# A change to a kernel

A Trainium2 kernel in raw Bass. Each change is traced through the code before it is run; then its result is given, and at the end why.

## The inputs

From the reference program:

~~~python
kernel_name = 'mk_prb_d1_jaxref_r8_79e585'
~~~

The reference program's inputs, by name, type and shape:

~~~text
L0_attn_X: float32 [2, 1024, 128]
L0_attn_Wq: float32 [16, 128, 128]
L0_attn_bq: float32 [16, 128]
L0_attn_Wk: float32 [16, 128, 128]
L0_attn_bk: float32 [16, 128]
L0_attn_Wv: float32 [16, 128, 64]
L0_attn_bv: float32 [16, 64]
L0_attn_Wo: float32 [1024, 128]
L0_attn_bo: float32 [128]
L0_attn_gamma: float32 [128]
L0_attn_beta: float32 [128]
L0_attn_lam: float32 []
L0_ffn_alpha: float32 []
L0_ffn_w_gate: float32 [128, 8]
L0_ffn_b_gate: float32 [8]
L0_ffn_W1m: float32 [128, 512]
L0_ffn_b1m: float32 [512]
L0_ffn_W2m: float32 [512, 128]
L0_ffn_b2m: float32 [128]
L0_ffn_W1e: float32 [8, 128, 512]
L0_ffn_b1e: float32 [8, 512]
L0_ffn_W2e: float32 [8, 512, 128]
L0_ffn_b2e: float32 [8, 128]
~~~

## The kernel

This version passes the check below. Parts that the changes do not touch are left out, as marked.

~~~python
from contextlib import ExitStack
import concourse.bass as bass
from concourse import mybir
F32 = mybir.dt.float32
F32R = mybir.dt.float32r
U32 = mybir.dt.uint32
ALU = mybir.AluOpType
ACT = mybir.ActivationFunctionType
AX = mybir.AxisListType
P = 128
B, S, E = 2, 1024, 128
H, D = 16, 64
TOK = B * S
NT = TOK // P
TB = S // P
IT = B * H
STEPS = IT * TB
QB = 4
KC = S // P
HID, NEXP, TOPK = 512, 8, 2
HC = HID // P
SETS = 1 + B * TOPK
LAG = 3
BANK = 512
UNITS = B * (1 + TOPK) * HC
SET_MAIN = 5 + B
SET_STEPS = SET_MAIN + 1 + 2 * (SETS - 1) + B + 2 * B + (SETS - 1)
COEF_AT, BIAS_AT, SUM_AT, ADD_AT = 20, (21, 22, 25, 26), (28, 29), (33, 36, 41, 44)
W2_AT = (49, 50, 52, 53, 57, 58, 60, 61)
OUT_LAG = 4
SQRT_AT = 5
BODY = 2 * TB
PROJ_AT = (2, 6)
SPLIT_W_AT = 7
W_COLS = 5 * D
LN_EPS = 1e-5
OUT_SCALE = 0.2
QK_SCALE = 0.125
def build(nc, X, Wq, bq, Wk, bk, Wv, bv, Wo, bo, gamma, beta, lam,
          alpha, w_gate, b_gate, W1m, b1m, W2m, b2m, W1e, b1e, W2e, b2e, out):
    v_scratch = nc.dram_tensor("v_scratch", (NT, P, H * D), F32, kind="Internal").ap()
    gate_scratch = nc.dram_tensor("gate_scratch", (1, B * TOPK), F32, kind="Internal").ap()
    with ExitStack() as ctx:
        def sb(name, cols, dt=F32):
            return ctx.enter_context(nc.sbuf_tensor(name, [P, cols], dt))
        def sem(name):
            return ctx.enter_context(nc.semaphore(name))
        x_all = sb("x_all", NT * E)
        x3 = x_all[:, :].rearrange("p (t e) -> p t e", e=E)
        xT_hi = sb("xT_hi", TOK, F32R)
        xT_lo = sb("xT_lo", TOK, F32R)
        y_acc = sb("y_acc", NT * E)
        y3 = y_acc[:, :].rearrange("p (t e) -> p t e", e=E)
        wo_dup = sb("wo_dup", H * E)
        wo3 = wo_dup[:, :].rearrange("p (h e) -> p h e", e=E)
        work = sb("work", 4096)
        pt = sb("pt", 8192)
        q_hi, q_lo = sb("q_hi", 2 * S, F32R), sb("q_lo", 2 * S, F32R)
        qx_hi, qx_lo = sb("qx_hi", 2 * S, F32R), sb("qx_lo", 2 * S, F32R)
        k_hi, k_lo = sb("k_hi", 2 * S, F32R), sb("k_lo", 2 * S, F32R)
        v_h = sb("v_h", 2 * KC * D)
        p_mix = sb("p_mix", 4 * S)
        o_t = sb("o_t", 2 * BANK)
        ident = sb("ident", P)
        w1_raw = sb("w1_raw", SETS * HID)
        w2 = sb("w2", SETS * HC * E)
        wqk_raw = sb("wqk_raw", W_COLS)
        wqk_hi = sb("wqk_hi", W_COLS, F32R)
        wqk_lo = sb("wqk_lo", W_COLS, F32R)
        qk_bias = sb("qk_bias", 6 * H)
        bq_in, bk_in, bkx_in = (qk_bias[:, i * H:(i + 1) * H] for i in range(3))
        bias_of = qk_bias[:, 3 * H:6 * H]
        b1_col = sb("b1_col", SETS * HC)
        b2_bc = sb("b2_bc", SETS * E)
        gb_bc = sb("gb_bc", 3 * E)
        small = sb("small", 256)
        top_idx = sb("top_idx", 8, U32)
        sum_x, mean_x, var_x = (small[:, i * NT:(i + 1) * NT] for i in range(3))
        std_x, rstd_x, tmp_x = (small[:, i * NT:(i + 1) * NT] for i in range(3, 6))
# ... lines 80 to 99 left out
        zero, eighth = small[:, 242:243], small[:, 243:244]
# ... lines 101 to 113 left out
        ps = ctx.enter_context(nc.psum_tensor("ps", [P, 8 * BANK], F32))
        slot = [ps[:, i * S:(i + 1) * S] for i in range(3)]
        pt_ps = ps[:, 6 * BANK:7 * BANK]
        o_ps = ps[:, 7 * BANK:8 * BANK]
        x_loaded = [sem(f"x_loaded{i}") for i in range(3)]
        small_loaded, bias_loaded, rows_loaded = sem("small_loaded"), sem("bias_loaded"), sem("rows_loaded")
        wv_loaded, wo_loaded, experts_loaded = sem("wv_loaded"), sem("wo_loaded"), sem("experts_loaded")
        main_loaded = sem("main_loaded")
        id_ready, ln_step, sqrt_done = sem("id_ready"), sem("ln_step"), sem("sqrt_done")
        xn_ready, xt_ps, xt_hi, xt_lo = sem("xn_ready"), sem("xt_ps"), sem("xt_hi"), sem("xt_lo")
        wv_split, v_mm, v_evac = sem("wv_split"), sem("v_mm"), sem("v_evac")
        v_stored = [sem(f"v_stored{i}") for i in range(TB)]
        route, route_mm, route_act = sem("route"), sem("route_mm"), sem("route_act")
        gates_out, gates_in, set_step = sem("gates_out"), sem("gates_in"), sem("set_step")
        bias_table, bias_ready = sem("bias_table"), sem("bias_ready")
        w_loaded, w_split, proj_mm = sem("w_loaded"), sem("w_split"), sem("proj_mm")
        hi_done, lo_done, q_crossed = sem("hi_done"), sem("lo_done"), sem("q_crossed")
        v_loaded = [sem(f"v_loaded{i}") for i in range(2)]
        s_ready, max_done, exp_done = sem("s_ready"), sem("max_done"), sem("exp_done")
        recip_done = sem("recip_done")
        scaled, mix_done = sem("scaled"), sem("mix_done")
        pt_ready, pt_evac = sem("pt_ready"), sem("pt_evac")
        pv_done, o_evac, y_mm, y_evac = sem("pv_done"), sem("o_evac"), sem("y_mm"), sem("y_evac")
        w1_split, h_mm = sem("w1_split"), sem("h_mm")
        h_done, out_mm, f_out = sem("h_done"), sem("out_mm"), sem("f_out")
        y_started, lny, lny_sqrt = sem("y_started"), sem("lny"), sem("lny_sqrt")
        stored = sem("stored")
        def after(eng, s, count):
            if not isinstance(count, int) or count > 0:
                eng.wait_ge(s, count)
        def now(g, k, lag=0):
            return not isinstance(g, int) or 0 <= g * BODY + k - lag < STEPS
        def attention(eng, step, lag, beside=None):
            for k in range(BODY):
                step(0, k)
            with eng.Fori(1, STEPS // BODY - 1) as g:
                for k in range(BODY):
                    step(g, k)
            for k in range(BODY):
                step(STEPS // BODY - 1, k)
            for k in range(lag):
                step(STEPS // BODY, k)
                if beside:
                    beside(k)
        TILES = []
        for k in range(BODY):
            TILES += [(k, 0), (k, 1)] + [(k, "proj")] * (k % TB in PROJ_AT)
        SLOT = {tile: n % 3 for n, tile in enumerate(TILES)}
        assert len(TILES) % 3 == 0
        def slot_free(g, tile):
            n = TILES.index(tile) - 3
            g, (k, what) = (g, TILES[n]) if n >= 0 else (g - 1, TILES[n])
            if isinstance(g, int) and (g < 0 or (what == "proj" and not now(g, k, -TB))):
                return None
            if what == "proj":
                return lo_done, 2 * (2 * g + k // TB) + 3 + PROJ_AT.index(k % TB)
            return exp_done, 2 * (g * BODY + k) + what + 1
        def xt_bank(i):
            bank = (6, 7, 2, 3)[i]
            return ps[:, bank * BANK:(bank + 1) * BANK]
        block = ctx.enter_context(nc.Block())
        @block.sync
        def _(sp):
            xv = X.rearrange("b (t p) e -> p (b t) e", p=P)
            half_b = TB // 2
            for part in range(2):
                t = slice(part * half_b, (part + 1) * half_b)
                sp.dma_start(x3[:, t, :], xv[:, t, :]).then_inc(x_loaded[part], 16)
            sp.dma_start(x3[:, TB:NT, :], xv[:, TB:NT, :]).then_inc(x_loaded[2], 16)
            sp.dma_start(wv_raw.rearrange("p (h d) -> p h d", h=H), Wv.rearrange("h e d -> e h d"))\
                .then_inc(wv_loaded, 16)
            sp.dma_start(bv_bc, bv.rearrange("h d -> (h d)").partition_broadcast(P)).then_inc(rows_loaded, 16)
            for i, v in enumerate((gamma, beta, bo)):
                sp.dma_start(gb_bc[:, i * E:(i + 1) * E], v.partition_broadcast(P)).then_inc(rows_loaded, 16)
            for half in range(2):
                sp.dma_start(wo3[half * D:(half + 1) * D, :, :], Wo.rearrange("(h d) e -> d h e", d=D))\
                    .then_inc(wo_loaded, 16)
            def load_set(s_, w1, b1, w2_, b2, loaded):
                sp.dma_start(w1r3[:, s_, :], w1).then_inc(loaded, 16)
                sp.dma_start(w24[:, s_, :, :], w2_.rearrange("(c p) e -> p c e", p=P)).then_inc(loaded, 16)
                sp.dma_start(b1_col[:, s_ * HC:(s_ + 1) * HC], b1).then_inc(loaded, 16)
                sp.dma_start(b2_bc[:, s_ * E:(s_ + 1) * E], b2.partition_broadcast(P)).then_inc(loaded, 16)
            sp.wait_ge(wv_split, 2)
            load_set(0, W1m, b1m, W2m, b2m, main_loaded)
            def cross_q(par):
                cols = slice(par * S, (par + 1) * S)
                for part, crossed in ((q_hi, qx_hi), (q_lo, qx_lo)):
                    for half in range(2):
                        sp.dma_start(crossed[half * D:(half + 1) * D, cols].bitcast(F32),
                                     part[(1 - half) * D:(2 - half) * D, cols].bitcast(F32)).then_inc(q_crossed, 16)
            def load_v(b, h, par):
                sp.dma_start(v_h[:, par * KC * D:(par + 1) * KC * D].rearrange("p (c d) -> p c d", d=D),
                             v_scratch.rearrange("(b c) p (h d) -> b h p c d", b=B, d=D)
                             [bass.ds(b, 1), bass.ds(h, 1), :, :, :].rearrange("o u p c d -> (o u p) c d"))\
                    .then_inc(v_loaded[par], 16)
            def load_w(h):
                for col, src, cols in ((0, Wk, P), (P, Wk, D), (P + D, Wq, P)):
                    sp.dma_start(wqk_raw[:, col:col + cols],
                                 src[bass.ds(h, 1), :, 0:cols].rearrange("o e c -> (o e) c")).then_inc(w_loaded, 16)
            sp.wait_ge(lo_done, 1)
            cross_q(0)
            sp.wait_ge(w_split, 3)
            load_w(1)
            for i in range(NT):
                sp.wait_ge(v_evac, 2 * i + 2)
                sp.dma_start(v_scratch[i, :, :], v_st[:, i % TB, :]).then_inc(v_stored[i % TB], 16)
            sp.wait_ge(w_split, 6)
            load_w(2)
            sp.wait_ge(route, 14)
            sp.dma_start(gate_scratch.rearrange("o (b k) -> (o b) k", b=B), gate_w).then_inc(gates_out, 16)
            for b in range(B):
                for c in range(TOPK):
                    e = sp.value_load(top_idx[b:b + 1, c:c + 1], min_val=0, max_val=NEXP - 1)
                    load_set(1 + TOPK * b + c, W1e[bass.ds(e, 1), :, :].rearrange("o a n -> (o a) n"),
                             b1e[bass.ds(e, 1), :, :].rearrange("o p c -> (o p) c"),
                             W2e[bass.ds(e, 1), :, :].rearrange("o n e -> (o n) e"),
                             b2e[bass.ds(e, 1), :].rearrange("o n -> (o n)"), experts_loaded)
            sp.wait_ge(gates_out, 16)
            sp.dma_start(gates, gate_scratch.rearrange("o n -> (o n)").partition_broadcast(P))\
                .then_inc(gates_in, 16)
            for v in v_stored:
                sp.wait_ge(v, 16 * B)
            load_v(0, 0, 0)
            def prepare(b, n, par):
                h, next_h = n - b * H, (n + 2) % H if isinstance(n, int) else n + 2 - b * H
                sp.wait_ge(lo_done, 2 * n + 1)
                cross_q(par)
                after(sp, pv_done, 2 * n - 2)
                load_v(b, h, par)
                if isinstance(n, int) and n + 2 >= IT:
                    return
                sp.wait_ge(w_split, 3 * n + 6)
                load_w(next_h)
            prepare(0, 1, 1)
            for b in range(B):
                with sp.Fori(b * H // 2 + (b == 0), (b + 1) * H // 2 - 1) as g:
                    for par in range(2):
                        prepare(b, 2 * g + par, par)
                for par in range(2):
                    prepare(b, (b + 1) * H - 2 + par, par)
            ov = out.rearrange("b (t p) e -> p (b t) e", p=P)
            for i in range(NT // 4):
                sp.wait_ge(f_out, i + 1)
                sp.dma_start(ov[:, 4 * i:4 * i + 4, :], y3[:, 4 * i:4 * i + 4, :]).then_inc(stored, 16)
            sp.wait_ge(stored, 16 * NT // 4)
        @block.gpsimd
        def _(pool):
            pool.memset(ident[:, :], 0.0).then_inc(id_ready, 1)
            pool.wait_ge(id_ready, 1)
            pool.affine_select(out=ident[:, :], in_=ident[:, :], compare_op=ALU.not_equal, fill=1.0,
                               base=0, pattern=[[-1, P]], channel_multiplier=1).then_inc(id_ready, 1)
            pool.dma_start(wg, w_gate).then_inc(small_loaded, 16)
            pool.dma_start(bg_bc, b_gate.partition_broadcast(B)).then_inc(small_loaded, 16)
            pool.dma_start(lam_in, lam.partition_broadcast(P)).then_inc(small_loaded, 16)
            pool.dma_start(al_in, alpha.partition_broadcast(P)).then_inc(small_loaded, 16)
            pool.memset(zero, 0.0).then_inc(id_ready, 1)
            pool.memset(eighth, QK_SCALE).then_inc(id_ready, 1)
            def split_w(n):
                pool.wait_ge(w_loaded, 48 * (n + 1))
                pool.tensor_tensor(wqk_raw[:, 3 * D:], wqk_raw[:, 3 * D:], eighth.to_broadcast([P, P]), ALU.mult)\
                    .then_inc(w_split, 1)
                after(pool, proj_mm, 2 * n)
                pool.wait_ge(w_split, 3 * n + 1)
                pool.tensor_tensor(wqk_hi[:, :], wqk_raw[:, :], zero.to_broadcast([P, W_COLS]), ALU.subtract)\
                    .then_inc(w_split, 1)
                pool.wait_ge(w_split, 3 * n + 2)
                pool.tensor_tensor(wqk_lo[:, :], wqk_raw[:, :], wqk_hi[:, :].bitcast(F32), ALU.subtract)\
                    .then_inc(w_split, 1)
            def start_y():
                pool.wait_ge(rows_loaded, 64)
                pool.tensor_copy(y3, gb_bc[:, 2 * E:3 * E].unsqueeze(1).to_broadcast([P, NT, E]))\
                    .then_inc(y_started, 1)
            bias = b2_bc[:, :].rearrange("p (s e) -> p s e", s=SETS)
            def set_main():
                pool.wait_ge(route, 14)
                pool.tensor_copy(coef[:, 0:1], a_mix).then_inc(set_step, 1)
                pool.tensor_scalar(gb_bc[:, 0:2 * E], gb_bc[:, 0:2 * E], OUT_SCALE, None, ALU.mult)\
                    .then_inc(set_step, 1)
                pool.wait_ge(main_loaded, 64)
                pool.wait_ge(set_step, 1)
                pool.tensor_scalar(bias[:, 0, :], bias[:, 0, :], coef[:, 0:1], None, ALU.mult).then_inc(set_step, 1)
                pool.tensor_scalar(w2[:, 0:HC * E], w2[:, 0:HC * E], coef[:, 0:1], None, ALU.mult)\
                    .then_inc(set_step, 1)
                pool.wait_ge(set_step, 3)
                pool.tensor_tensor(bias[:, 0, :], bias[:, 0, :], gb_bc[:, E:2 * E], ALU.add).then_inc(set_step, 1)
                pool.wait_ge(set_step, 5)
                pool.wait_ge(xn_ready, 2 * B)
                for b in range(B):
                    add_row(bias[:, 0, :], b * TB, (b + 1) * TB)
            def add_row(row, t0, t1):
                xb = x3[:, t0:t1, :]
                pool.tensor_tensor(xb, xb, row.unsqueeze(1).to_broadcast([P, t1 - t0, E]), ALU.add)\
                    .then_inc(set_step, 1)
            def set_expert(n):
                if n == COEF_AT:
                    pool.wait_ge(gates_in, 16)
                    pool.wait_ge(experts_loaded, 64 * (SETS - 1))
                    pool.wait_ge(route, 14)
                    pool.tensor_scalar(coef[:, 1:SETS], gates, a_rest, None, ALU.mult).then_inc(set_step, 1)
                if n in BIAS_AT:
                    s_ = 1 + BIAS_AT.index(n)
                    pool.wait_ge(set_step, SET_MAIN + 1)
                    pool.tensor_scalar(bias[:, s_, :], bias[:, s_, :], coef[:, s_:s_ + 1], None, ALU.mult)\
                        .then_inc(set_step, 1)
                if n in SUM_AT:
                    first = 1 + TOPK * SUM_AT.index(n)
                    pool.wait_ge(set_step, SET_MAIN + SETS)
                    pool.tensor_tensor(bias[:, first, :], bias[:, first, :], bias[:, first + 1, :], ALU.add)\
                        .then_inc(set_step, 1)
                if n in ADD_AT:
                    part = ADD_AT.index(n)
                    pool.wait_ge(set_step, SET_MAIN + SETS + B)
                    add_row(bias[:, 1 + TOPK * (part // 2), :], part * TB // 2, (part + 1) * TB // 2)
                if n in W2_AT:
                    part = W2_AT.index(n)
                    cols = slice((2 + part) * HC * E // 2, (3 + part) * HC * E // 2)
                    s_ = 1 + part // 2
                    pool.tensor_scalar(w2[:, cols], w2[:, cols], coef[:, s_:s_ + 1], None, ALU.mult)\
                        .then_inc(set_step, 1)
            pool.wait_ge(id_ready, 4)
            pool.wait_ge(w_loaded, 48)
            pool.tensor_tensor(wqk_raw[:, 3 * D:], wqk_raw[:, 3 * D:], eighth.to_broadcast([P, P]), ALU.mult)\
                .then_inc(w_split, 1)
            pool.wait_ge(w_split, 2)
            pool.tensor_tensor(wqk_lo[:, :], wqk_raw[:, :], wqk_hi[:, :].bitcast(F32), ALU.subtract)\
                .then_inc(w_split, 1)
            pool.wait_ge(wv_split, 1)
            pool.tensor_tensor(wv_lo, wv_raw, wv_hi.bitcast(F32), ALU.subtract).then_inc(wv_split, 1)
            start_y()
            split_w(1)
            set_main()
            def step(g, k):
                n, km = g * BODY + k, (k - 1) % BODY
                if now(g, k, 1):
                    e1 = p_mix[:, km % 4 * S:(km % 4 + 1) * S]
                    e2 = e2_buf[:, km % 4 * S:(km % 4 + 1) * S]
                    pool.wait_ge(recip_done, 2 * n)
                    pool.tensor_scalar(e2, e2, l_inv[:, 2 * km + 1:2 * km + 2], l1_neg[:, km % 4:km % 4 + 1],
                                       ALU.mult, ALU.mult).then_inc(scaled, 1)
                    pool.wait_ge(scaled, n)
                    pool.tensor_tensor(e1, e1, e2, ALU.add).then_inc(mix_done, 1)
                if k % TB == SPLIT_W_AT and now(g, k, -2 * TB):
                    split_w(g * 2 + k // TB + 2)
                set_expert(n)
                s_ = k - TB - 1
                if isinstance(g, int) and g == STEPS // BODY - 1 and 0 <= s_ < SETS:
                    pool.wait_ge(s_ready, 2 * TB * (IT - 1))
                    pool.tensor_tensor(w1_hi[s_], w1r3[:, s_, :], zero.to_broadcast([P, HID]), ALU.subtract)\
                        .then_inc(w1_split, 1)
                    pool.wait_ge(w1_split, 2 * s_ + 1)
                    pool.tensor_tensor(w1_lo[s_], w1r3[:, s_, :], w1_hi[s_].bitcast(F32), ALU.subtract)\
                        .then_inc(w1_split, 1)
            for n in range(STEPS + 1):
                step(n // BODY, n % BODY)
        @block.tensor
        def _(pe):
            pe.wait_ge(id_ready, 2)
            def turn_x(b):
                for i in range(b * TB, (b + 1) * TB):
                    if i % 4 == 0:
                        pe.wait_ge(xn_ready, i // 4 + 1)
                    mm = pe.transpose(xt_bank(i // 4)[:, i % 4 * P:(i % 4 + 1) * P], p_mix[:, i * E:(i + 1) * E],
                                      ident[:, :])
                    if i % 4 == 3:
                        mm.then_inc(xt_ps, 1)
            def proj(n, w, into):
                t0 = n // H * S
                pe.wait_ge(w_split, 3 * n + 3)
                for j, (wt, a) in enumerate(((wqk_hi, xT_hi), (wqk_lo, xT_hi), (wqk_hi, xT_lo))):
                    for half in range(2):
                        if isinstance(n, int) and n == 0 and j != 1:
                            pe.wait_ge((xt_hi, xt_hi, xt_lo)[j], half + 1)
                        col = half * D if w else 3 * D
                        mm = pe.matmul(into[:, half * BANK:(half + 1) * BANK], wt[:, col:col + P],
                                       a[:, bass.ds(t0 + half * BANK, BANK)], start=j == 0, stop=j == 2)
                mm.then_inc(proj_mm, 1)
            turn_x(0)
            proj(0, 0, slot[0])
            proj(0, 1, slot[2])
            turn_x(1)
            pe.wait_ge(wv_split, 2)
            for i in range(NT):
                for hv in range(2):
                    u = 2 * i + hv
                    bank = 4 + (u + 2) % 4
                    if u == 2:
                        pe.wait_ge(lo_done, 2)
                    if u % 8 == 0:
                        pe.wait_ge(xt_lo, i // 4 + 1)
                    if u == 14:
                        pe.wait_ge(route, 2)
                        pe.wait_ge(small_loaded, 64)
                        pe.matmul(ps[0:B, 2 * BANK:2 * BANK + NEXP], mean_tok, wg, start=True, stop=True)\
                            .then_inc(route_mm, 1)
                    after(pe, v_evac, u - 3)
                    for j, (a, w) in enumerate(((xT_hi, wv_hi), (xT_lo, wv_hi), (xT_hi, wv_lo))):
                        mm = pe.matmul(ps[:, bank * BANK:(bank + 1) * BANK], a[:, i * P:(i + 1) * P],
                                       w[:, hv * BANK:(hv + 1) * BANK], start=j == 0, stop=j == 2)
# ... lines 412 to 427 left out
            def turn(g, k, half):
                n = g * BODY + k - LAG
                if half == 0:
                    pe.wait_ge(mix_done, n + 1)
                after(pe, pt_evac, 2 * n + half)
                pe.nop(nofuse=True)
                rows = slice(half * D, (half + 1) * D)
                for c in range(KC):
                    col = (k - LAG) % 4 * S + c * P
                    mm = pe.transpose(pt_ps[:, c * D:(c + 1) * D], p_mix[rows, col:col + P], ident[rows, rows])
                mm.then_inc(pt_ready, 1)
            def pv(g, kb, c0):
                blk = g * (BODY // QB) + kb
                if c0 == 0:
# ... lines 442 to 452 left out
            def out_proj(g, kb):
                head = (g * 2 + kb // 2 - 1) % H
                pe.wait_ge(o_evac, g * (BODY // QB) + kb - 1)
                for t in range(QB):
                    col = (kb % 2) * BANK + t * P
                    mm = pe.matmul(o_ps[:, t * E:(t + 1) * E], o_t[:, col:col + P],
                                   wo_dup[:, bass.ds(head * E, E)], start=True, stop=True, skip_group_check=True)
                mm.then_inc(y_mm, 1)
            def step(g, k):
                kb, j = divmod(k, QB)
                if now(g, k):
                    if k % TB == 0:
                        pe.wait_ge(lo_done, 2 * (g * 2 + k // TB) + 2)
                        pe.wait_ge(q_crossed, 64 * (g * 2 + k // TB + 1))
                    scores(g, k, 0)
                    if j != 2:
                        scores(g, k, 1)
                if now(g, k, LAG):
                    turn(g, k, 0)
                if j == 2 and now(g, k):
                    scores(g, k, 1)
                back = 1 if j == 3 else 2
                if j in (3, 0) and now(g, k - j, back * QB):
                    pv(g, kb - back, 0 if j == 3 else 4)
                    pv(g, kb - back, 2 if j == 3 else 6)
                if j == 1 and now(g, k - j, 2 * QB):
                    out_proj(g, kb)
                if k % TB in PROJ_AT and now(g, k, -TB):
                    free = slot_free(g, (k, "proj"))
                    if free:
                        pe.wait_ge(*free)
                    proj(g * 2 + k // TB + 1, PROJ_AT.index(k % TB), slot[SLOT[k, "proj"]])
                if now(g, k, LAG):
                    turn(g, k, 1)
            def hidden_mm(u):
                b, i = divmod(u, (1 + TOPK) * HC)
                f, c = divmod(i, HC)
                set_ = 0 if f == 0 else TOPK * b + f
                after(pe, h_done, u - 2)
                for j, (w, a) in enumerate(((w1_hi, xT_hi), (w1_lo, xT_hi), (w1_hi, xT_lo))):
                    for half in range(2):
                        t0 = b * S + half * BANK
                        mm = pe.matmul(slot[u % 3][:, half * BANK:(half + 1) * BANK],
                                       w[set_][:, c * P:(c + 1) * P],
                                       a[:, t0:t0 + BANK], start=j == 0, stop=j == 2)
                mm.then_inc(h_mm, 1)
            def output_mm(u):
# ... lines 500 to 502 left out
                if i == 0:
                    after(pe, f_out, 2 * b)
                for t in range(TB):
                    out_ps = ps[:, 6 * BANK + t * E:6 * BANK + (t + 1) * E]
# ... lines 507 to 511 left out
            def start_hidden(k):
                if k == 1:
                    pe.wait_ge(exp_done, 2 * STEPS)
                    pe.wait_ge(w1_split, 2 * SETS)
                if 1 <= k <= OUT_LAG:
                    hidden_mm(k - 1)
# ... lines 518 to 520 left out
            for u in range(OUT_LAG, UNITS + OUT_LAG):
                if u < UNITS and u != switch + 1:
                    hidden_mm(u)
                if u == switch:
                    hidden_mm(u + 1)
                if u == OUT_LAG:
                    pe.wait_ge(y_evac, STEPS // QB)
                    pe.wait_ge(set_step, SET_STEPS)
                if u >= OUT_LAG:
                    output_mm(u - OUT_LAG)
        @block.scalar
        def _(act):
            for col, src, cols in ((P + D, Wq, P), (0, Wk, P), (P, Wk, D)):
                act.dma_start(wqk_raw[:, col:col + cols], src[0, :, 0:cols]).then_inc(w_loaded, 16)
            act.dma_start(bq_in, bq).then_inc(bias_loaded, 16)
            act.dma_start(bk_in, bk).then_inc(bias_loaded, 16)
            for half in range(2):
                act.dma_start(bkx_in[half * D:(half + 1) * D, :], bk[(1 - half) * D:(2 - half) * D, :])\
                    .then_inc(bias_loaded, 16)
            def high_x(i):
                act.wait_ge(xt_ps, i + 1)
                act.activation(xT_hi[:, i * BANK:(i + 1) * BANK], xt_bank(i), ACT.Copy,
                               accum_out=rowsum[:, i:i + 1]).then_inc(xt_hi, 1)
            def sqrt_var(b):
                act.wait_ge(ln_step, 7 * b + 3)
                act.activation(std_x[:, b * TB:(b + 1) * TB], var_x[:, b * TB:(b + 1) * TB], ACT.Sqrt)\
                    .then_inc(sqrt_done, 1)
            sqrt_var(0)
            act.wait_ge(w_split, 1)
            act.activation(wqk_hi[:, :], wqk_raw[:, :], ACT.Copy).then_inc(w_split, 1)
            high_x(0)
            high_x(1)
            act.wait_ge(wv_loaded, 16)
            act.activation(wv_hi, wv_raw, ACT.Copy).then_inc(wv_split, 1)
            sqrt_var(1)
            act.wait_ge(bias_loaded, 64)
            bias3 = bias_of.rearrange("p (h w) -> p h w", w=3)
            act.mul(bias3[:, :, 0], bq_in, QK_SCALE).then_inc(bias_table, 1)
            act.activation(bias3[:, :, 1], bk_in, ACT.Copy).then_inc(bias_table, 1)
            act.activation(bias3[:, :, 2], bkx_in, ACT.Copy).then_inc(bias_table, 1)
            act.wait_ge(bias_table, 3)
            def next_bias(n, par):
                act.activation(bias_now[par], bias_of[:, bass.ds(n % H * 3, 3)], ACT.Copy).then_inc(bias_ready, 1)
            def high_part(n, par, w, tile):
                act.wait_ge(bias_ready, n + 1)
                act.wait_ge(proj_mm, 2 * n + 1 + w)
                if w == 0:
                    act.activation(q_hi[:, par * S:(par + 1) * S], tile, ACT.Identity, bias=bias_now[par][:, 0:1],
                                   scale=1.0).then_inc(hi_done, 1)
                else:
                    for half in range(2):
                        hi = act.activation(k_hi[:, par * S + half * BANK:par * S + (half + 1) * BANK],
                                            tile[:, half * BANK:(half + 1) * BANK], ACT.Identity,
                                            bias=bias_now[par][:, 1 + half:2 + half], scale=1.0)
                    hi.then_inc(hi_done, 1)
            next_bias(0, 0)
            high_part(0, 0, 0, slot[0])
# ... lines 578 to 582 left out
            def exps(g, k, s):
                n = g * BODY + k
                act.wait_ge(max_done, 2 * n + s + 1)
                if s == 0:
                    after(act, pt_ready, 2 * (n - 3))
                else:
                    after(act, mix_done, n - 3)
                m, l = (k % 2) * 2 + s, (k % 4) * 2 + s
                act.activation((p_mix, e2_buf)[s][:, k % 4 * S:(k % 4 + 1) * S], slot[SLOT[k, s]], ACT.Exp,
                               bias=neg_max[:, m:m + 1], scale=1.0, accum_out=l_sum[:, l:l + 1])\
                    .then_inc(exp_done, 1)
            def evac_pt(g, k, half):
                kb, j = divmod(k - LAG, QB)
                if half == 0 and isinstance(g, int) and g * BODY + k == LAG:
                    for v in v_stored:
                        act.wait_ge(v, 16 * B)
                if half == 0 and j == 0:
                    after(act, pv_done, g * (BODY // QB) + kb - 1)
                act.wait_ge(pt_ready, 2 * (g * BODY + k - LAG) + half + 1)
                act.activation(pt4[:, kb % 2, :, j * P + half * D:j * P + (half + 1) * D],
                               pt_ps.rearrange("p (c q) -> p c q", c=KC), ACT.Copy).then_inc(pt_evac, 1)
            def step(g, k):
                p = k - 1
                if p % TB in PROJ_AT and now(g, p, -TB):
                    high_part(g * 2 + p // TB + 1, (p // TB + 1) % 2, PROJ_AT.index(p % TB),
                              slot[SLOT[p, "proj"]])
                if now(g, k, LAG):
                    evac_pt(g, k, 0)
                if now(g, k):
                    exps(g, k, 0)
                if k % TB in PROJ_AT and now(g, k):
                    exps(g, k, 1)
                if now(g, k, LAG):
                    evac_pt(g, k, 1)
                if k % TB not in PROJ_AT and now(g, k):
                    exps(g, k, 1)
                n, par = g * 2 + k // TB + 1, (k // TB + 1) % 2
                if k % TB == 0 and now(g, k, -TB):
                    next_bias(n, par)
            def gelu(u):
                if u == SQRT_AT:
                    act.wait_ge(lny, 10)
                    act.activation(std_x, var_x, ACT.Sqrt).then_inc(lny_sqrt, 1)
                b, i = divmod(u, (1 + TOPK) * HC)
                f, c = divmod(i, HC)
                col = (0 if f == 0 else TOPK * b + f) * HC + c
                act.wait_ge(h_mm, u + 1)
                after(act, out_mm, u - 3)
                act.activation(hidden[u % 4], slot[u % 3], ACT.Gelu_apprx_tanh, bias=b1_col[:, col:col + 1],
                               scale=1.0).then_inc(h_done, 1)
            def start_gelu(k):
                if k == 2:
                    act.wait_ge(set_step, SET_STEPS)
                if 2 <= k <= 4:
                    gelu(k - 2)
# ... lines 638 to 641 left out
        def _(dve):
# ... lines 643 to 645 left out
            def inv_std(t, s, base):
                dve.reciprocal(rstd_x[:, t], std_x[:, t]).then_inc(s, 1)
                dve.wait_ge(s, base + 1)
                dve.tensor_tensor(tmp_x[:, t], rstd_x[:, t], rstd_x[:, t], ALU.mult).then_inc(s, 1)
                dve.wait_ge(s, base + 2)
                dve.scalar_tensor_tensor(out=tmp_x[:, t], in0=tmp_x[:, t], scalar=-0.5, in1=var_x[:, t],
                                         op0=ALU.mult, op1=ALU.mult).then_inc(s, 1)
                dve.wait_ge(s, base + 3)
                dve.scalar_tensor_tensor(out=rstd_x[:, t], in0=tmp_x[:, t], scalar=1.5, in1=rstd_x[:, t],
                                         op0=ALU.add, op1=ALU.mult).then_inc(s, 1)
            def low_x(i):
                dve.wait_ge(xt_hi, i + 1)
                dve.tensor_tensor(xT_lo[:, i * BANK:(i + 1) * BANK], xt_bank(i),
                                  xT_hi[:, i * BANK:(i + 1) * BANK].bitcast(F32), ALU.subtract).then_inc(xt_lo, 1)
            def stats(t0, t1):
                for t in range(t0, t1):
                    last = dve.bn_stats(parts[:, t, :], x3[:, t, :])
                return last
            def moments_of(b):
                dve.wait_ge(ln_step, 7 * b + 1)
                for t in range(b * TB, (b + 1) * TB):
                    last = dve.bn_aggr(moments[:, t, :], parts[:, t, :])
                last.then_inc(ln_step, 1)
                dve.wait_ge(ln_step, 7 * b + 2)
                dve.tensor_scalar(var_x[:, b * TB:(b + 1) * TB], moments[:, b * TB:(b + 1) * TB, 1],
                                  LN_EPS, None, ALU.add).then_inc(ln_step, 1)
            def normalise(b):
                dve.wait_ge(sqrt_done, b + 1)
                inv_std(slice(b * TB, (b + 1) * TB), ln_step, 7 * b + 3)
                dve.wait_ge(ln_step, 7 * b + 7)
                for t in range(b * TB, (b + 1) * TB):
                    norm = dve.tensor_scalar(xn3[:, t, :], x3[:, t, :], moments[:, t, 0:1], rstd_x[:, t:t + 1],
                                             ALU.subtract, ALU.mult)
                    if t % 4 == 3:
                        norm.then_inc(xn_ready, 1)
# ... lines 681 to 692 left out
            normalise(1)
            def low_part(n, par, w, tile):
                dve.wait_ge(hi_done, 2 * n + 1 + w)
                if w == 0:
# ... lines 697 to 700 left out
                else:
                    for half in range(2):
                        cols = slice(par * S + half * BANK, par * S + (half + 1) * BANK)
                        lo = dve.scalar_tensor_tensor(out=k_lo[:, cols], in0=tile[:, half * BANK:(half + 1) * BANK],
                                                      scalar=bias_now[par][:, 1 + half:2 + half],
                                                      in1=k_hi[:, cols].bitcast(F32), op0=ALU.add, op1=ALU.subtract)
                    lo.then_inc(lo_done, 1)
            def evac_v(first, end):
                for u in range(first, end):
                    i, hv = divmod(u, 2)
                    bank = 4 + (u + 2) % 4
                    dve.wait_ge(v_mm, u + 1)
                    if hv == 0:
                        after(dve, v_stored[i % TB], 16 * (i // TB))
                    dve.tensor_tensor(v_st[:, i % TB, hv * BANK:(hv + 1) * BANK],
                                      ps[:, bank * BANK:(bank + 1) * BANK],
                                      bv_bc[:, hv * BANK:(hv + 1) * BANK], ALU.add).then_inc(v_evac, 1)
# ... lines 718 to 722 left out
            dve.wait_ge(route, 1)
            dve.tensor_scalar(mean_tok, mean_tok, 1.0 / S, None, ALU.mult).then_inc(route, 1)
            dve.wait_ge(rows_loaded, 64)
            evac_v(0, 12)
# ... lines 727 to 734 left out
            dve.wait_ge(route, 6)
            dve.tensor_scalar(prob, prob, lg_sum, None, ALU.mult).then_inc(route, 1)
            dve.wait_ge(route, 7)
            dve.max(top8, prob).then_inc(route, 1)
# ... lines 739 to 743 left out
            dve.wait_ge(route, 11)
            dve.tensor_scalar(gate_w, top8[:, 0:TOPK], lg_sum, None, ALU.mult).then_inc(route, 1)
            dve.tensor_scalar(lam_neg, lam_in, -1.0, None, ALU.mult).then_inc(route, 1)
            dve.tensor_scalar(a_rest, a_mix, -1.0, 1.0, ALU.mult, ALU.add).then_inc(route, 1)
            evac_v(20, 2 * NT)
            def row_max(g, k, s):
                m = (k % 2) * 2 + s
                dve.wait_ge(s_ready, 2 * (g * BODY + k) + s + 1)
                dve.tensor_reduce(neg_max[:, m:m + 1], slot[SLOT[k, s]], AX.X, ALU.max, negate=True)\
                    .then_inc(max_done, 1)
            def add_y(g, kb):
                if isinstance(g, int) and g == 0 and kb == 2:
                    dve.wait_ge(y_started, 1)
                dve.wait_ge(y_mm, g * (BODY // QB) + kb - 1)
                tile0 = (g * 2 + kb // 2 - 1) // H * TB + (kb % 2) * QB
                for t in range(QB):
                    tile = y_acc[:, bass.ds((tile0 + t) * E, E)]
                    r1 = (((kb - 2) * QB + t) % BODY) * 2
                    add = dve.scalar_tensor_tensor(out=tile, in0=o_ps[:, t * E:(t + 1) * E],
                                                   scalar=l_inv[:, r1:r1 + 1], in1=tile,
                                                   op0=ALU.mult, op1=ALU.add)
                add.then_inc(y_evac, 1)
            def step(g, k):
                kb, j = divmod(k, QB)
                m, km = g * BODY + k - 1, (k - 1) % BODY
                l, r, e = (km % 4) * 2, km * 2, km % 4
                def inv_sums():
                    dve.wait_ge(exp_done, 2 * m + 2)
                    after(dve, scaled, m - 3)
                    dve.reciprocal(l_inv[:, r:r + 2], l_sum[:, l:l + 2]).then_inc(recip_done, 1)
                    dve.tensor_scalar(l1_neg[:, e:e + 1], l_sum[:, l:l + 1], lam_neg, None, ALU.mult)\
                        .then_inc(recip_done, 1)
                if j == 3 and now(g, k, 1):
                    inv_sums()
                if now(g, k):
                    row_max(g, k, 0)
                if j == 2 and now(g, k, 1):
                    inv_sums()
                p = k - 1
                if p % TB in PROJ_AT and now(g, p, -TB):
                    low_part(g * 2 + p // TB + 1, (p // TB + 1) % 2, PROJ_AT.index(p % TB),
                             slot[SLOT[p, "proj"]])
                if now(g, k):
                    row_max(g, k, 1)
                if j < 2 and now(g, k, 1):
                    inv_sums()
                if j == 0 and now(g, k - j, 2 * QB):
                    dve.wait_ge(pv_done, g * (BODY // QB) + kb - 1)
                    dve.tensor_copy(o_t[:, (kb % 2) * BANK:(kb % 2 + 1) * BANK], o_ps).then_inc(o_evac, 1)
                if j == 1 and now(g, k - j, 2 * QB):
                    add_y(g, kb)
            def norm_y(part):
                half = part % 2
                tiles = slice(half * TB, (half + 1) * TB)
                yb = y3[:, tiles, :]
                def over_tokens(v):
                    return v[:, tiles].unsqueeze(2).to_broadcast([P, TB, E])
                if part in (0, 1):
                    dve.wait_ge(y_evac, STEPS // QB)
                    dve.tensor_reduce(sum_x[:, tiles], yb, AX.X, ALU.add).then_inc(lny, 1)
                    if half:
                        dve.wait_ge(lny, 2)
                        dve.tensor_scalar(mean_x, sum_x, 1.0 / E, None, ALU.mult).then_inc(lny, 1)
                elif part in (2, 3):
                    dve.wait_ge(lny, 3)
                    dve.tensor_tensor(yb, yb, over_tokens(mean_x), ALU.subtract).then_inc(lny, 1)
                elif part in (4, 5):
                    dve.wait_ge(lny, 4 + half)
                    dve.tensor_tensor(y_sq[:, tiles, :], yb, yb, ALU.mult).then_inc(lny, 1)
                elif part in (6, 7):
                    dve.wait_ge(lny, 6 + half)
                    dve.tensor_reduce(sum_x[:, tiles], y_sq[:, tiles, :], AX.X, ALU.add).then_inc(lny, 1)
                    if half:
                        dve.wait_ge(lny, 9)
                        dve.tensor_scalar(var_x, sum_x, 1.0 / E, LN_EPS, ALU.mult, ALU.add).then_inc(lny, 1)
            def finish_y(part):
                if part == 0:
                    dve.wait_ge(lny_sqrt, 1)
                    inv_std(slice(0, NT), lny, 10)
                elif part <= 3 * B:
# ... lines 824 to 826 left out
                    other = (rstd_x[:, tiles].unsqueeze(2).to_broadcast([P, TB, E]),
                             gb_bc[:, 0:E].unsqueeze(1).to_broadcast([P, TB, E]), x3[:, tiles, :])[what]
                    dve.wait_ge(lny, 13 + part)
                    dve.tensor_tensor(yb, yb, other, (ALU.mult, ALU.mult, ALU.add)[what]).then_inc(lny, 1)
            def sum_up(b):
                dve.wait_ge(lny, 17 + 3 * b)
                dve.wait_ge(out_mm, (b + 1) * UNITS // B)
                for quad in range(2):
                    bank = ps[:, (6 + quad) * BANK:(7 + quad) * BANK]
                    part = y_acc[:, (2 * b + quad) * BANK:(2 * b + quad + 1) * BANK]
                    dve.tensor_tensor(part, part, bank, ALU.add).then_inc(f_out, 1)
            attention(dve, step, QB + 3)
            for part in range(9):
# ... lines 840 to 844 left out
_INS = ["L0_attn_X", "L0_attn_Wq", "L0_attn_bq", "L0_attn_Wk", "L0_attn_bk", "L0_attn_Wv", "L0_attn_bv",
# ... lines 846 to 848 left out
def kernel(**inputs):
# ... lines 850 to 854 left out
    for name in _INS:
# ... lines 856 to 862 left out
        args.append(nc.dram_tensor(f"in_{name}", a.shape, mybir.dt.from_np(a.dtype), kind="ExternalInput").ap())
    args.append(nc.dram_tensor("out", (B, S, E), F32, kind="ExternalOutput").ap())
# ... lines 865 to 868 left out
~~~

## The check

Each version is built for the chip and then run in the instruction-level simulator with its race detector on. The run must end, and the outputs must be finite and agree with the reference within bounds. A version can fail by a data race, a semaphore race, a deadlock, NaN or inf, wrong values, a read of memory that it has not written, or a refusal by the build. The simulator fills memory that was never written with NaN and refuses most reads of bytes that still belong to an earlier tile.

## Change 1, to the kernel above

~~~diff
--- before.py
+++ after.py
@@ -33,12 +33,14 @@
 PROJ_AT = (2, 6)
 SPLIT_W_AT = 7
 W_COLS = 5 * D
+NW = 2
 LN_EPS = 1e-5
 OUT_SCALE = 0.2
 QK_SCALE = 0.125
 def build(nc, X, Wq, bq, Wk, bk, Wv, bv, Wo, bo, gamma, beta, lam,
           alpha, w_gate, b_gate, W1m, b1m, W2m, b2m, W1e, b1e, W2e, b2e, out):
     v_scratch = nc.dram_tensor("v_scratch", (NT, P, H * D), F32, kind="Internal").ap()
+    w_scratch = nc.dram_tensor("w_scratch", (2 * H, P, W_COLS), F32, kind="Internal").ap()
     gate_scratch = nc.dram_tensor("gate_scratch", (1, B * TOPK), F32, kind="Internal").ap()
     with ExitStack() as ctx:
         def sb(name, cols, dt=F32):
@@ -64,9 +66,9 @@
         ident = sb("ident", P)
         w1_raw = sb("w1_raw", SETS * HID)
         w2 = sb("w2", SETS * HC * E)
-        wqk_raw = sb("wqk_raw", W_COLS)
-        wqk_hi = sb("wqk_hi", W_COLS, F32R)
-        wqk_lo = sb("wqk_lo", W_COLS, F32R)
+        wqk_raw = sb("wqk_raw", 2 * W_COLS)
+        wqk_hi = sb("wqk_hi", NW * W_COLS, F32R)
+        wqk_lo = sb("wqk_lo", NW * W_COLS, F32R)
         qk_bias = sb("qk_bias", 6 * H)
         bq_in, bk_in, bkx_in = (qk_bias[:, i * H:(i + 1) * H] for i in range(3))
         bias_of = qk_bias[:, 3 * H:6 * H]
@@ -126,7 +128,8 @@
         route, route_mm, route_act = sem("route"), sem("route_mm"), sem("route_act")
         gates_out, gates_in, set_step = sem("gates_out"), sem("gates_in"), sem("set_step")
         bias_table, bias_ready = sem("bias_table"), sem("bias_ready")
-        w_loaded, w_split, proj_mm = sem("w_loaded"), sem("w_split"), sem("proj_mm")
+        w_loaded, w_ready = [[sem(f"{what}{i}") for i in range(NW)] for what in ("w_loaded", "w_ready")]
+        w_split, w_stored, proj_mm = sem("w_split"), sem("w_stored"), sem("proj_mm")
         hi_done, lo_done, q_crossed = sem("hi_done"), sem("lo_done"), sem("q_crossed")
         v_loaded = [sem(f"v_loaded{i}") for i in range(2)]
         s_ready, max_done, exp_done = sem("s_ready"), sem("max_done"), sem("exp_done")
@@ -171,6 +174,10 @@
         def xt_bank(i):
             bank = (6, 7, 2, 3)[i]
             return ps[:, bank * BANK:(bank + 1) * BANK]
+        def raw_w(n, c0, c1):
+            return wqk_raw[:, n % 2 * W_COLS + c0:n % 2 * W_COLS + c1]
+        def w_of(part, n):
+            return part[:, n % NW * W_COLS:(n % NW + 1) * W_COLS]
         block = ctx.enter_context(nc.Block())
         @block.sync
         def _(sp):
@@ -206,19 +213,26 @@
                              v_scratch.rearrange("(b c) p (h d) -> b h p c d", b=B, d=D)
                              [bass.ds(b, 1), bass.ds(h, 1), :, :, :].rearrange("o u p c d -> (o u p) c d"))\
                     .then_inc(v_loaded[par], 16)
-            def load_w(h):
+            def load_w(n):
+                after(sp, w_ready[n % NW], 32 * (n // NW))
                 for col, src, cols in ((0, Wk, P), (P, Wk, D), (P + D, Wq, P)):
-                    sp.dma_start(wqk_raw[:, col:col + cols],
-                                 src[bass.ds(h, 1), :, 0:cols].rearrange("o e c -> (o e) c")).then_inc(w_loaded, 16)
+                    sp.dma_start(raw_w(n, col, col + cols), src[n, :, 0:cols]).then_inc(w_loaded[n % NW], 16)
+            def store_w(n):
+                sp.wait_ge(w_ready[n % NW], 32 * (n // NW + 1))
+                for i, part in enumerate((wqk_hi, wqk_lo)):
+                    sp.dma_start(w_scratch[2 * n + i, :, :], w_of(part, n).bitcast(F32)).then_inc(w_stored, 16)
+            def reload_w(n):
+                for i, part in enumerate((wqk_hi, wqk_lo)):
+                    sp.dma_start(w_of(part, n).bitcast(F32), w_scratch[2 * (n - H) + i, :, :]).then_inc(w_ready[n % NW], 16)
             sp.wait_ge(lo_done, 1)
             cross_q(0)
-            sp.wait_ge(w_split, 3)
             load_w(1)
             for i in range(NT):
                 sp.wait_ge(v_evac, 2 * i + 2)
                 sp.dma_start(v_scratch[i, :, :], v_st[:, i % TB, :]).then_inc(v_stored[i % TB], 16)
-            sp.wait_ge(w_split, 6)
-            load_w(2)
+                if i % 2 and i // 2 < NW:
+                    store_w(i // 2)
+                    load_w(i // 2 + 2)
             sp.wait_ge(route, 14)
             sp.dma_start(gate_scratch.rearrange("o (b k) -> (o b) k", b=B), gate_w).then_inc(gates_out, 16)
             for b in range(B):
@@ -234,23 +248,21 @@
             for v in v_stored:
                 sp.wait_ge(v, 16 * B)
             load_v(0, 0, 0)
-            def prepare(b, n, par):
-                h, next_h = n - b * H, (n + 2) % H if isinstance(n, int) else n + 2 - b * H
+            def prepare(n):
+                par = n % 2
                 sp.wait_ge(lo_done, 2 * n + 1)
                 cross_q(par)
                 after(sp, pv_done, 2 * n - 2)
-                load_v(b, h, par)
-                if isinstance(n, int) and n + 2 >= IT:
-                    return
-                sp.wait_ge(w_split, 3 * n + 6)
-                load_w(next_h)
-            prepare(0, 1, 1)
-            for b in range(B):
-                with sp.Fori(b * H // 2 + (b == 0), (b + 1) * H // 2 - 1) as g:
-                    for par in range(2):
-                        prepare(b, 2 * g + par, par)
-                for par in range(2):
-                    prepare(b, (b + 1) * H - 2 + par, par)
+                load_v(n // H, n % H, par)
+                if NW <= n + NW - 1 < H:
+                    store_w(n + NW - 1)
+                if n + NW + 1 < H:
+                    load_w(n + NW + 1)
+                if H <= n + 2 < IT:
+                    sp.wait_ge(w_stored, 32 * H)
+                    reload_w(n + 2)
+            for n in range(1, IT):
+                prepare(n)
             ov = out.rearrange("b (t p) e -> p (b t) e", p=P)
             for i in range(NT // 4):
                 sp.wait_ge(f_out, i + 1)
@@ -269,16 +281,16 @@
             pool.memset(zero, 0.0).then_inc(id_ready, 1)
             pool.memset(eighth, QK_SCALE).then_inc(id_ready, 1)
             def split_w(n):
-                pool.wait_ge(w_loaded, 48 * (n + 1))
-                pool.tensor_tensor(wqk_raw[:, 3 * D:], wqk_raw[:, 3 * D:], eighth.to_broadcast([P, P]), ALU.mult)\
+                hi, lo = w_of(wqk_hi, n), w_of(wqk_lo, n)
+                pool.wait_ge(w_loaded[n % NW], 48 * (n // NW + 1))
+                pool.tensor_tensor(raw_w(n, 3 * D, W_COLS), raw_w(n, 3 * D, W_COLS), eighth.to_broadcast([P, P]), ALU.mult)\
                     .then_inc(w_split, 1)
-                after(pool, proj_mm, 2 * n)
-                pool.wait_ge(w_split, 3 * n + 1)
-                pool.tensor_tensor(wqk_hi[:, :], wqk_raw[:, :], zero.to_broadcast([P, W_COLS]), ALU.subtract)\
+                after(pool, proj_mm, 2 * (n - NW) + 2)
+                pool.wait_ge(w_split, 2 * n + 1)
+                pool.tensor_tensor(hi, raw_w(n, 0, W_COLS), zero.to_broadcast([P, W_COLS]), ALU.subtract)\
                     .then_inc(w_split, 1)
-                pool.wait_ge(w_split, 3 * n + 2)
-                pool.tensor_tensor(wqk_lo[:, :], wqk_raw[:, :], wqk_hi[:, :].bitcast(F32), ALU.subtract)\
-                    .then_inc(w_split, 1)
+                pool.wait_ge(w_split, 2 * n + 2)
+                pool.tensor_tensor(lo, raw_w(n, 0, W_COLS), hi.bitcast(F32), ALU.subtract).then_inc(w_ready[n % NW], 32)
             def start_y():
                 pool.wait_ge(rows_loaded, 64)
                 pool.tensor_copy(y3, gb_bc[:, 2 * E:3 * E].unsqueeze(1).to_broadcast([P, NT, E]))\
@@ -331,16 +343,17 @@
                     pool.tensor_scalar(w2[:, cols], w2[:, cols], coef[:, s_:s_ + 1], None, ALU.mult)\
                         .then_inc(set_step, 1)
             pool.wait_ge(id_ready, 4)
-            pool.wait_ge(w_loaded, 48)
-            pool.tensor_tensor(wqk_raw[:, 3 * D:], wqk_raw[:, 3 * D:], eighth.to_broadcast([P, P]), ALU.mult)\
+            pool.wait_ge(w_loaded[0], 48)
+            pool.tensor_tensor(raw_w(0, 3 * D, W_COLS), raw_w(0, 3 * D, W_COLS), eighth.to_broadcast([P, P]), ALU.mult)\
                 .then_inc(w_split, 1)
             pool.wait_ge(w_split, 2)
-            pool.tensor_tensor(wqk_lo[:, :], wqk_raw[:, :], wqk_hi[:, :].bitcast(F32), ALU.subtract)\
-                .then_inc(w_split, 1)
+            pool.tensor_tensor(w_of(wqk_lo, 0), raw_w(0, 0, W_COLS), w_of(wqk_hi, 0).bitcast(F32), ALU.subtract)\
+                .then_inc(w_ready[0], 32)
             pool.wait_ge(wv_split, 1)
             pool.tensor_tensor(wv_lo, wv_raw, wv_hi.bitcast(F32), ALU.subtract).then_inc(wv_split, 1)
             start_y()
-            split_w(1)
+            for n in range(1, NW):
+                split_w(n)
             set_main()
             def step(g, k):
                 n, km = g * BODY + k, (k - 1) % BODY
@@ -352,8 +365,8 @@
                                        ALU.mult, ALU.mult).then_inc(scaled, 1)
                     pool.wait_ge(scaled, n)
                     pool.tensor_tensor(e1, e1, e2, ALU.add).then_inc(mix_done, 1)
-                if k % TB == SPLIT_W_AT and now(g, k, -2 * TB):
-                    split_w(g * 2 + k // TB + 2)
+                if k % TB == SPLIT_W_AT and g * 2 + k // TB + NW < H:
+                    split_w(g * 2 + k // TB + NW)
                 set_expert(n)
                 s_ = k - TB - 1
                 if isinstance(g, int) and g == STEPS // BODY - 1 and 0 <= s_ < SETS:
@@ -376,20 +389,20 @@
                                       ident[:, :])
                     if i % 4 == 3:
                         mm.then_inc(xt_ps, 1)
-            def proj(n, w, into):
+            def proj(n, par, w_count, w, into):
                 t0 = n // H * S
-                pe.wait_ge(w_split, 3 * n + 3)
+                pe.wait_ge(w_ready[par], w_count)
                 for j, (wt, a) in enumerate(((wqk_hi, xT_hi), (wqk_lo, xT_hi), (wqk_hi, xT_lo))):
                     for half in range(2):
                         if isinstance(n, int) and n == 0 and j != 1:
                             pe.wait_ge((xt_hi, xt_hi, xt_lo)[j], half + 1)
-                        col = half * D if w else 3 * D
+                        col = par * W_COLS + (half * D if w else 3 * D)
                         mm = pe.matmul(into[:, half * BANK:(half + 1) * BANK], wt[:, col:col + P],
                                        a[:, bass.ds(t0 + half * BANK, BANK)], start=j == 0, stop=j == 2)
                 mm.then_inc(proj_mm, 1)
             turn_x(0)
-            proj(0, 0, slot[0])
-            proj(0, 1, slot[2])
+            proj(0, 0, 32, 0, slot[0])
+            proj(0, 0, 32, 1, slot[2])
             turn_x(1)
             pe.wait_ge(wv_split, 2)
             for i in range(NT):
@@ -481,7 +494,7 @@
                     free = slot_free(g, (k, "proj"))
                     if free:
                         pe.wait_ge(*free)
-                    proj(g * 2 + k // TB + 1, PROJ_AT.index(k % TB), slot[SLOT[k, "proj"]])
+                    proj(g * 2 + k // TB + 1, (k // TB + 1) % 2, 32 * (g + k // TB + 1), PROJ_AT.index(k % TB), slot[SLOT[k, "proj"]])
                 if now(g, k, LAG):
                     turn(g, k, 1)
             def hidden_mm(u):
@@ -531,7 +544,7 @@
         @block.scalar
         def _(act):
             for col, src, cols in ((P + D, Wq, P), (0, Wk, P), (P, Wk, D)):
-                act.dma_start(wqk_raw[:, col:col + cols], src[0, :, 0:cols]).then_inc(w_loaded, 16)
+                act.dma_start(raw_w(0, col, col + cols), src[0, :, 0:cols]).then_inc(w_loaded[0], 16)
             act.dma_start(bq_in, bq).then_inc(bias_loaded, 16)
             act.dma_start(bk_in, bk).then_inc(bias_loaded, 16)
             for half in range(2):
@@ -547,7 +560,7 @@
                     .then_inc(sqrt_done, 1)
             sqrt_var(0)
             act.wait_ge(w_split, 1)
-            act.activation(wqk_hi[:, :], wqk_raw[:, :], ACT.Copy).then_inc(w_split, 1)
+            act.activation(w_of(wqk_hi, 0), raw_w(0, 0, W_COLS), ACT.Copy).then_inc(w_split, 1)
             high_x(0)
             high_x(1)
             act.wait_ge(wv_loaded, 16)
~~~

### Trace

1. The hunks in order.
 - Constants and DRAM: `NW = 2`; `w_scratch` [32, 128, 640] F32.
 - SBUF: `wqk_raw`, `wqk_hi`, `wqk_lo` each double to two 640-column slots.
 - Semaphores: `w_loaded[2]`, `w_ready[2]`, `w_split` (now 2 per head), `w_stored`.
 - Helpers: `raw_w` and `w_of`, both indexed by `n % 2`.
 - SP: `load_w` is rewritten; `store_w` and `reload_w` are new; the V-store loop gains stores; `prepare` is unrolled, with the `w_split` wait gone.
 - Pool: `split_w` writes a slot and increments `w_ready` by 32; the prologue is renamed; splits stop at head 15.
 - PE: `proj` takes a parity and a count.
 - ACT: the first load and the first high part are renamed.

2. Space. Each of the three buffers grows by 2560 bytes, 7.5 KiB in all. The printed allocations come to 40 KiB (x_all, xT_hi, xT_lo, y_acc, wo_dup), 16 (work), 32 (pt), 48 (the q, qx and k buffers), 4 (v_h), 16 (p_mix), 4 (o_t), 0.5 (ident), 20 (w1_raw, w2), 15 (wqk) and about 5.5 of small ones. That is about 201 KiB, below the roughly 208 KiB usable. Any allocation in the omitted lines cannot be added; nothing printed overflows.

3. Counts on Pool. Head 0: the multiply takes `w_split` to 1, ACT's copy takes it to 2, and Pool's low part waits for 2 and gives `w_ready[0]` = 32. Head 1: the multiply gives 3, the hi write waits `2*1+1 = 3` and gives 4, and the low part waits 4. Head 15: the waits are 31 and 32. `w_loaded[n % 2]` for head 15 is 48·8 = 384, that is, eight odd heads at 48 each. All agree.

4. Counts on PE. For k//8 = 0 the head is 2g+1, slot 1, and the count is 32(g+1). For g = 7 that is head 15 and 256. For k//8 = 1 the head is 2g+2, slot 0, and the count is 32(g+2). For g = 7 that is head 16 and 288, which is eight splits plus one reload. The column term `par * W_COLS` matches `w_of`. The counts are consistent.

5. Can SP block for ever? `load_w(1)` waits for nothing. `store_w(1)` at i = 3 waits for `w_ready[1]` = 32, which `split_w(1)` supplies before `set_main`. `prepare(1)` does `store_w(2)`, waiting for 64, supplied by Pool at step 7 of head 0; that step needs head 0's scores and mixes, and the V load and the crossing were issued before. `prepare(14)` issues `store_w(15)` and then waits `w_stored` = 512 = 16 heads · 32, all already issued. No cycle appears.

6. Raw slot reuse. `load_w(2)` writes raw slot 0 after `w_ready[0]` ≥ 32. Pool's low part is the last reader, and it came after ACT's copy through `w_split` 2. `load_w(n+3)` at `prepare(n)` waits for head n+1's count in the same way. This closes on `after(sp, w_ready[n % NW], 32 * (n // NW))`.

7. May `split_w(2)` overwrite hi/lo slot 0 while `store_w(0)` still reads it? There is no wait on `w_stored`. However, `split_w(2)` waits for `w_loaded[0]` = 96, whose increments come from `load_w(2)`, issued after `store_w(0)` on the same SP queue. Both sides have 128 partitions, so 16 engines take part in each. The Trainium skill's DMA page states that the semaphore write lands only after every earlier write of that SDMA engine, so all sixteen shares of the store have finished. In hardware terms this closes. Whether the race detector credits that order is unknown, so the verdict does not rest on it. The same holds for later pairs up to `store_w(13)` and `load_w(15)`.

8. `w_scratch` reads. `reload_w(16)` follows `sp.wait_ge(w_stored, 32 * H)`, which is the total over all stores, so no partial fill can pass it. Index `2 * (n - H) + i` matches the store's `2 * n + i`. The bytes are written before they are read.

9. Who frees the hi/lo slot for `reload_w(n + 2)`? In `prepare(n)` the target is slot `n % 2`, which holds head n's weights. The preceding waits are `lo_done` ≥ 2n+1, `pv_done` ≥ 2n−2 and `w_stored` ≥ 512. Head n is read twice by `proj`: w = 0 for q and w = 1 for k, through `wt[:, col:col + P]`. Does 2n+1 cover both?

10. `low_part` is partly left out, but the counts fix its step: SP crosses q of head 0 after `lo_done` 1, and PE starts the head after `lo_done` 2n+2. So 2n+1 means only the q half is done. The k projection of head n is emitted at k % 8 = 6 of head n−1 and the q projection at k % 8 = 2, by `PROJ_AT = (2, 6)`.

11. Does `pv_done` cover it? There is one increment per four-step block, since DVE waits `kb - 1` for block kb−2. The count 2n−2 ends with the second block of head n−2, finished by PE at j = 0 of the second block of head n−1, which is k % 8 = 4. That precedes the `proj` at k % 8 = 6 in PE order, so neither wait covers the k projection.

12. By hand for n = 15: `prepare(15)` passes at `lo_done` 31 and `pv_done` 28, around step 4 of head 14, with `w_stored` already 512. The remaining `if` bodies are skipped: `store_w` needs 16 < 16 and `load_w` needs 18 < 16. SP then issues `reload_w(17)`, writing hi and lo slot 1 with head 1's weights. PE has yet to run `proj(15, ..., w=1)` at step 6, reading slot 1. Its wait, `w_ready[1]` ≥ 256, was met by `split_w(15)`, so it does not hold off the reload. Nothing makes the reload wait for `proj_mm` 32.

13. Is n = 14 any better? `store_w(15)` waits for `split_w(15)`, which waits for `proj_mm` 28, head 13 only. Pool's step 7 of head 13 follows the mix of step 6, whose scores precede `proj(14, w=1)` on PE. So `reload_w(16)` is also unordered against that projection, though issued later in time. For n = 16 to 29 the gap is as for n = 15. Splits themselves are covered by `after(pool, proj_mm, 2 * (n - NW) + 2)`; the reload path has no counterpart.

14. Remaining places. `.bitcast(F32)` on F32R slots for DMA has matching element size on both sides. Pool touches only SBUF. ACT's renamed loads give `w_loaded[0]` = 48, which Pool awaits. `reload_w(n + 2)` adds to `w_ready` only after `proj(n, w=0)` has passed its own count, so that wait is not filled by wrong increments.

15. Weighing. The reload overwriting hi/lo slots before the k projection has read them is unordered on every schedule, and for n = 15 onward the reload can start about two steps ahead of that read. A head's k would then use another head's weights, which would also be wrong values, but the race detector is expected to report the conflicting SBUF accesses first. Step 7's order is a lesser doubt with the same outcome. The forecast is a data race.

Verdict before the run: it fails with a data race (chance of passing: 5 in 100).

### Result

The version failed with a data race.

~~~text
RaceCondition: Single-core race (core 0)
WRITE(wqk_hi) without proper synchronization with prior op READ(wqk_hi) which is PE instruction #3656, but this WRITE is only synchronized with PE instructions through #3651. The current op is SDMA packets on HWDGE queue of SP (qSPDynamicHW) engines 0,1,2,3,4,5,6,7,8,9,10,11,12,13,14,15 (#200 on engine 0).
Prior Instruction I-3419 :  PE Matmult out=[dt.float32@ps_set:[[4096, 128], [1, 512]]] in=[dt.float32r@xT_lo_set:R[PE_tmp_3214][[2048, 128], [1, 512]], dt.float32r@wqk_hi_set:[[640, 128], [1, 128]]] start_tensor_calc=False stop_tensor_calc=True tile_size=(128, 128) tile_position=(0, 0) 
Current Instruction I-422 :  SP DMACopy wait:S[w_stored]>=512 out=[dt.float32@wqk_hi_set:[[640, 128], [1, 320]]] in=[dt.float32@w_scratch_set:[[320, 128], [1, 320]]] queue=qSPDynamicHW mode=Copy oob_is_err=True cce_op=AluOpType.bypass single_packet=False ant_dge_precooked=True  update:S[w_ready0]+=16
~~~

## Trying a fix

Step 13 found it. The WRITE of `wqk_hi` columns 0 to 319, after `w_stored` >= 512 and giving `w_ready0`, is `reload_w(16)`; the READ, PE #3656, is head 14's k projection in slot 0. `reload_w` lacks a `proj_mm` wait, for every reload.

~~~diff
--- before.py
+++ after.py
@@ -223,4 +223,5 @@
                     sp.dma_start(w_scratch[2 * n + i, :, :], w_of(part, n).bitcast(F32)).then_inc(w_stored, 16)
             def reload_w(n):
+                sp.wait_ge(proj_mm, 2 * (n - NW) + 2)
                 for i, part in enumerate((wqk_hi, wqk_lo)):
                     sp.dma_start(w_of(part, n).bitcast(F32), w_scratch[2 * (n - H) + i, :, :]).then_inc(w_ready[n % NW], 16)
~~~

`proj_mm` reaches 2n+2 only after both projections of head n, so each `reload_w(n + 2)` waits for every reader of its slot, up to 60 for head 31. SP has already issued head n's crossing and V load, so PE can reach that projection: no cycle is seen. The splits through head 15 come before the reported write, so step 7's doubt weighs less. A fault in later heads may still be hidden. Chance of passing: 86 in 100.

The patched version passed the check.

The run confirms that the `proj_mm` wait ends the reported race and that no later head hides a fault the check sees; the patched version was not run on a chip. It cures the fault. It gives up only the reload's unsafe early start, since SP's next wait, `lo_done` 2n+3, comes later anyway. The stores' reads of the slots are covered by the `w_stored` 512 wait that stands before each reload.

## Why change 1 failed

The rule is that a DMA may overwrite a slot only after its last reader has finished. It comes from the message, and the Trainium skill's overview calls unsynchronised access to the same memory a real hazard, so a chip could load another head's weights. Before the change, `after(pool, proj_mm, 2 * n)` stood before each overwrite of the single slot.

The trace in hindsight. Steps 9 to 13 decided it.

Step 1 is false in "two 640-column slots" and "[32, 128, 640]": `W_COLS = 5 * D` is 320. Step 2 is therefore false in "grows by 2560 bytes, 7.5 KiB in all" (1280 bytes, 3.75 KiB), in "15 (wqk)" (7.5 KiB) and in "about 201 KiB" (about 193.5 KiB).

Step 7's open doubt is settled for the checker: the patched version adds no `w_stored` wait before the splits. Steps 10 and 11 inferred `lo_done` and `pv_done` counts from lines partly left out.

To carry over. When a change adds a new path that refills a buffer, check that this path too waits for the last reader of the slot: here both projections, not only the first one, which `lo_done` 2n+1 covers.
